# A change to a kernel

A Trainium2 kernel in Tile for eight cores. Each change is traced through the code before it is run; then its result is given, and at the end why.

## The inputs

From the reference program:

~~~python
kernel_name = 'mk_flamingo_gated_d1_seqx_r4_4b00b1'
~~~

The reference program's inputs, by name, type and shape, before any split over the cores:

~~~text
x: bfloat16 [8, 256, 512]
fside_S2_0: bfloat16 [256]
ctx_2048: bfloat16 [8, 256, 512]
g_xattn: bfloat16 [1]
g_ffn: bfloat16 [1]
L0_xattn_k: bfloat16 [32, 512]
L0_ffn_router_w: bfloat16 [512, 8]
L0_ffn_gate_w: bfloat16 [8, 512, 1024]
L0_ffn_up_w: bfloat16 [8, 512, 1024]
L0_ffn_down_w: bfloat16 [8, 1024, 512]
~~~

## The kernel

This version passes the check below.

~~~python
import concourse.bass as bass
import concourse.tile as tile
from concourse import mybir
from concourse.kernels.custom_comms.mesh import tile_mesh_einops_device
F32 = mybir.dt.float32
BF16 = mybir.dt.bfloat16
F16 = mybir.dt.float16
U32 = mybir.dt.uint32
I32 = mybir.dt.int32
ALU = mybir.AluOpType
ACTF = mybir.ActivationFunctionType
AX = mybir.AxisListType
ET = mybir.EngineType
SHARD = ("core_a", "core_b", "hbm")
GROUPS = [list(range(8))]
C = 64
EPS = 1e-5
def input_shard_spec():
    return {
        "x": (None, SHARD, None),
        "ctx_2048": (None, SHARD, None),
        "fside_S2_0": (SHARD,),
        "L0_xattn_k": (SHARD, None),
        "L0_ffn_gate_w": (SHARD, None, None),
        "L0_ffn_up_w": (SHARD, None, None),
        "L0_ffn_down_w": (SHARD, None, None),
    }
def bc(ap, axis, n):
    u = ap.unsqueeze(axis)
    shape = list(u.shape)
    shape[axis] = n
    return u.to_broadcast(shape)
def kernel(tc: tile.TileContext, ins: dict, outs: list) -> None:
    nc = tc.nc
    x, ctx = ins["x"], ins["ctx_2048"]
    kin, skip = ins["L0_xattn_k"], ins["fside_S2_0"]
    rw = ins["L0_ffn_router_w"]
    gw, uw, dw = ins["L0_ffn_gate_w"], ins["L0_ffn_up_w"], ins["L0_ffn_down_w"]
    out = outs[0]
    kpad = nc.dram_tensor("kpad", [1, 256], BF16, kind="Internal")
    with (
        tc.sbuf_pool(name="const", bufs=1) as cp,
        tc.sbuf_pool(name="big", bufs=1) as bp,
        tc.sbuf_pool(name="work", bufs=2) as wp,
    ):
        nc.scalar.preload_act_table(ACTF.Silu)
        zero = cp.tile([1, 128], BF16, name="zero")
        nc.vector.memset(zero[:], 0.0)
        hank = bp.tile([128, 4, 512], BF16, name="hank")
        xt = [bp.tile([128, 512], BF16, name=f"x{t}") for t in range(2)]
        ct = [bp.tile([128, 512], BF16, name=f"c{t}") for t in range(2)]
        gws = bp.tile([128, 4, 1024], BF16, name="gws")
        uws = bp.tile([128, 4, 1024], BF16, name="uws")
        dws = bp.tile([128, 8, 512], BF16, name="dws")
        skt = cp.tile([128, 2], BF16, name="skt")
        gg = cp.tile([128, 2], BF16, name="gg")
        rwb = cp.tile([128, 4, 8], BF16, name="rwb")
        def rows(src, t):
            return src[:, :, :].rearrange("b (t d) l -> t d b l", t=2)[1 - t]
        with tc.manual_schedule(engines={ET.SP}):
            nc.sync.dma_start(out=xt[0][:], in_=rows(x, 0))
            nc.sync.dma_start(
                out=hank[:, 2:4], in_=bass.AP(kin, 2 * 512 - 127, [[1, 128], [512, 2], [1, 512]])
            )
            nc.sync.dma_start(out=ct[0][:], in_=rows(ctx, 0))
            nc.sync.dma_start(out=xt[1][:], in_=rows(x, 1))
            nc.sync.dma_start(out=ct[1][:], in_=rows(ctx, 1))
            nc.sync.dma_start(out=kpad[:, 128:256], in_=kin[0:1, 0:128])
            nc.sync.dma_start(out=kpad[:, 0:128], in_=zero[:])
            nc.sync.dma_start(
                out=hank[:, 1], in_=bass.AP(kin, 512 - 127, [[1, 128], [1, 512]])
            )
            nc.sync.dma_start(
                out=hank[:, 0, 128:512], in_=bass.AP(kin, 1, [[1, 128], [1, 384]])
            )
            nc.sync.dma_start(
                out=rwb[:], in_=rw[:, :].rearrange("(k p) e -> p k e", p=128)
            )
            for t in range(2):
                nc.sync.dma_start(
                    out=skt[:, t : t + 1],
                    in_=bass.AP(skip, 16 * (1 - t), [[1, 16], [0, 8], [1, 1]]),
                )
            nc.sync.dma_start(
                out=gg[:, 0:1], in_=ins["g_xattn"][:].partition_broadcast(128)
            )
            nc.sync.dma_start(
                out=gg[:, 1:2], in_=ins["g_ffn"][:].partition_broadcast(128)
            )
            nc.sync.dma_start(
                out=hank[:, 0, 0:128], in_=bass.AP(kpad, 1, [[1, 128], [1, 128]])
            )
            nc.sync.dma_start(out=gws[:], in_=gw[0].rearrange("(k p) i -> p k i", p=128))
            nc.sync.dma_start(out=uws[:], in_=uw[0].rearrange("(k p) i -> p k i", p=128))
            nc.sync.dma_start(out=dws[:], in_=dw[0].rearrange("(k p) i -> p k i", p=128))
        ones = cp.tile([128, 128], BF16, name="ones")
        onesf = cp.tile([128, 128], F32, name="onesf")
        identb = cp.tile([128, 128], BF16, name="identb")
        identf = cp.tile([128, 128], F32, name="identf")
        identh = cp.tile([128, 128], F16, name="identh")
        flipb = cp.tile([128, 128], BF16, name="flipb")
        mhalf = cp.tile([128, 1], F32, name="mhalf")
        iq = cp.tile([128, 128], F32, name="iq")
        prow = cp.tile([128, 1], F32, name="prow")
        pint = cp.tile([128, 1], I32, name="pint")
        ustrict = cp.tile([128, 128], BF16, name="ustrict")
        slot = cp.tile([128, 512], F16, name="slot")
        iota8 = cp.tile([128, 8], F32, name="iota8")
        def sel(out_, in_, step, base, mult, op):
            nc.gpsimd.affine_select(
                out=out_[:], in_=in_[:], pattern=[[step, 128]], compare_op=op,
                fill=0.0, base=base, channel_multiplier=mult,
            )
        def iota(ap, pattern, mult):
            nc.gpsimd.iota(ap, pattern, base=0, channel_multiplier=mult,
                           allow_small_or_imprecise_dtypes=True)
        x2 = [bp.tile([128, 512], F32, name=f"x2_{t}") for t in range(2)]
        hh = [bp.tile([128, 512], F16, name=f"h_{t}") for t in range(2)]
        mask = [bp.tile([128, 8], BF16, name=f"mask{t}") for t in range(2)]
        xs = [bp.tile([128, 512], F32, name=f"xs{t}") for t in range(2)]
        Pm = [bp.tile([128, 512], F16, name=f"P{t}") for t in range(2)]
        toep = bp.tile([128, 4, 512], BF16, name="toep")
        kva = [bp.tile([128, 4, 2, 512], F16, name=f"kva{t}") for t in range(2)]
        kvb = [bp.tile([128, 4, 2, 512], F16, name=f"kvb{t}") for t in range(2)]
        cT = [bp.tile([128, 4, 128], BF16, name=f"cT{t}") for t in range(2)]
        va = [bp.tile([128, 4, 128], F16, name=f"va{t}") for t in range(2)]
        vb = [bp.tile([128, 4, 128], F16, name=f"vb{t}") for t in range(2)]
        v = [bp.tile([128, 512], F32, name=f"v{t}") for t in range(2)]
        st_a = [bp.tile([128, 6], F32, name=f"st_a{t}") for t in range(2)]
        st_b = [bp.tile([128, 4, 6], F32, name=f"st_b{t}") for t in range(2)]
        tg = cp.tile([128, 2], F32, name="tg")
        rwf = cp.tile([128, 4, 8], F32, name="rwf")
        blk = [cp.tile([128, 128], F32, name=f"blk{t}") for t in range(2)]
        x2T = [bp.tile([128, 4, 128], F32, name=f"x2T{t}") for t in range(2)]
        def norm_coeffs(mv, key):
            ve = bp.tile([128, 1], F32, name=f"ve{key}")
            rs = bp.tile([128, 1], F32, name=f"rs{key}")
            nb = bp.tile([128, 1], F32, name=f"nb{key}")
            nc.gpsimd.tensor_scalar(ve[:], mv[:, 1:2], EPS, None, ALU.add)
            nc.gpsimd.tensor_tensor(rs[:], ve[:], mhalf[:], ALU.pow)
            nc.gpsimd.tensor_tensor(nb[:], mv[:, 0:1], rs[:], ALU.mult)
            nc.gpsimd.tensor_scalar(nb[:], nb[:], -1.0, None, ALU.mult)
            return rs, nb
        with (
            tc.psum_pool(name="mm", bufs=4) as mm,
            tc.psum_pool(name="pt", bufs=2) as pt,
            tc.psum_pool(name="pa", bufs=1) as pa,
            tc.psum_pool(name="pr", bufs=1) as pr,
            tc.manual_schedule(engines={ET.PE, ET.DVE, ET.Activation, ET.Pool}),
        ):
            prods = {}
            def c_transpose(t):
                cps = pt.tile([128, 512], BF16, name="tp")
                for lt in range(4):
                    nc.tensor.transpose(
                        cps[:, lt * 128 : (lt + 1) * 128],
                        ct[t][:, lt * 128 : (lt + 1) * 128], identb[:],
                    )
                nc.scalar.copy(out=cT[t][:].rearrange("p a b -> p (a b)"), in_=cps[:])
            def norm(t):
                mv = bp.tile([128, 2], F32, name=f"mv{t}")
                nc.vector.bn_stats(st_a[t][:], xt[t][:])
                nc.vector.bn_aggr(mv[:], st_a[t][:])
                rs, nb = norm_coeffs(mv, f"a{t}")
                nc.scalar.activation(
                    v[t][:], xt[t][:], ACTF.Identity, bias=nb[:, 0:1], scale=rs[:, 0:1]
                )
            def split(t):
                vps = pt.tile([128, 512], F32, name="tp")
                for lt in range(4):
                    nc.tensor.transpose(
                        vps[:, lt * 128 : (lt + 1) * 128],
                        v[t][:, lt * 128 : (lt + 1) * 128], identf[:],
                    )
                va32 = wp.tile([128, 512], F32, name="va32")
                nc.vector.tensor_scalar(
                    va32[:].bitcast(U32), vps[:].bitcast(U32), 0xFFE00000, None,
                    ALU.bitwise_and,
                )
                nc.scalar.copy(out=va[t][:].rearrange("p a b -> p (a b)"), in_=va32[:])
                nc.vector.tensor_tensor(
                    vb[t][:].rearrange("p a b -> p (a b)"), vps[:], va32[:], ALU.subtract
                )
            def products(t, mt):
                for h2 in range(2):
                    cs = slice(h2 * 64, h2 * 64 + 64)
                    for dst, src in ((kva[t], va[t]), (kvb[t], vb[t])):
                        nc.vector.tensor_tensor(
                            dst[:, mt, h2].rearrange("p (i j b) -> p i j b", i=8, j=8),
                            bc(src[:, mt, cs].rearrange("p (i b) -> p i b", i=8), 2, 8),
                            bc(cT[t][:, mt, cs].rearrange("p (j b) -> p j b", j=8), 1, 8),
                            ALU.mult,
                        )
            def skip_term(t):
                w = wp.tile([128, 512], F32, name="w")
                nc.gpsimd.tensor_tensor(w[:], v[t][:], ct[t][:], ALU.mult)
                sps = pt.tile([128, 512], F32, name="tp")
                nc.tensor.matmul(sps[:], blk[t][:], w[:], start=True, stop=True)
                ss = wp.tile([128, 512], F32, name="ss")
                nc.scalar.copy(out=ss[:], in_=sps[:])
                nc.gpsimd.tensor_tensor(ss[:], ss[:], ct[t][:], ALU.mult)
                nc.gpsimd.tensor_add(out=xs[t][:], in0=ss[:], in1=xt[t][:])
            def flip(h):
                fp = pt.tile([128, 512], F32, name="tp")
                nc.tensor.matmul(fp[:], flipb[:], hank[:, h], start=True, stop=True)
                nc.scalar.copy(out=toep[:, h], in_=fp[:])
            def causal(ap, n):
                nc.gpsimd.affine_select(
                    out=ap, in_=ap, pattern=[[0, n], [1, 128]], compare_op=ALU.is_ge,
                    fill=0.0, base=-127, channel_multiplier=1,
                )
            def gates():
                nc.scalar.activation(tg[:], gg[:], ACTF.Tanh)
                h2p = cp.tile([128, 1], F32, name="h2p")
                nc.vector.tensor_scalar(h2p[:], prow[:], 64.0, 1000.0, ALU.is_ge, ALU.mult)
                nc.vector.tensor_scalar(pint[:], pint[:], 7, None, ALU.bitwise_and)
                pb = cp.tile([128, 1], F32, name="pb")
                nc.vector.tensor_tensor(pb[:], pint[:], h2p[:], ALU.add)
                for t in range(2):
                    sk = cp.tile([128, 1], F32, name=f"sk{t}")
                    nc.vector.tensor_tensor(sk[:], skt[:, t : t + 1], tg[:, 0:1], ALU.mult)
                    nc.vector.tensor_scalar(
                        blk[t][:], iq[:], pb[:, 0:1], sk[:, 0:1], ALU.is_equal, ALU.mult
                    )
                nc.vector.tensor_copy(out=rwf[:], in_=rwb[:])
                rps = pr.tile([128, 512], F32, name="r")
                for k in range(4):
                    nc.tensor.matmul(
                        rps[:, 0:8], onesf[:], rwf[:, k], start=(k == 0), stop=(k == 3)
                    )
                rmean = cp.tile([128, 8], F32, name="rmean")
                nc.vector.tensor_scalar(rmean[:], rps[:, 0:8], 1.0 / 512, None, ALU.mult)
                nc.vector.tensor_tensor(rwf[:], rwf[:], bc(rmean[:], 1, 4), ALU.subtract)
            def conv(t, lt):
                yps = []
                for h2 in range(2):
                    yp = mm.tile([128, 512], F32, name="mm")
                    n = 0
                    for mt in range(lt + 1):
                        d = lt - mt
                        for kv in (kva[t], kvb[t]):
                            nc.tensor.matmul(
                                yp[:], toep[:, 2 - 2 * t + h2, d * 128 : (d + 1) * 128],
                                kv[:, mt, h2], start=(n == 0), stop=(n == 2 * lt + 1),
                            )
                            n += 1
                    yps.append(yp)
                prods[t, lt] = yps
            def prod(t, lt):
                pr_ = wp.tile([128, 8, 2, 64], F32, name="prod")
                for h2 in range(2):
                    cs = slice(h2 * 64, h2 * 64 + 64)
                    nc.vector.tensor_tensor(
                        pr_[:, :, h2, :].rearrange("p i (j b) -> p i j b", j=8),
                        prods[t, lt][h2][:].rearrange("p (i j b) -> p i j b", i=8, j=8),
                        bc(cT[t][:, lt, cs].rearrange("p (i b) -> p i b", i=8), 2, 8),
                        ALU.mult,
                    )
                src, ni = pr_, 8
                if (t, lt) != (1, 3):
                    src, ni = wp.tile([128, 4, 2, 64], F32, name="half"), 4
                    nc.gpsimd.tensor_add(out=src[:], in0=pr_[:, 0:4], in1=pr_[:, 4:8])
                prods[t, lt] = (src, ni)
            def accum(t, lt):
                ls = slice(lt * 128, (lt + 1) * 128)
                src, ni = prods[t, lt]
                A = pa.tile([128, 128], F32, name="A")
                for i in range(ni):
                    nc.tensor.matmul(
                        A[:], src[:, i].rearrange("p a b -> p (a b)"), identf[:],
                        start=(i == 0), stop=(i == ni - 1), is_transpose=True,
                    )
                nc.vector.scalar_tensor_tensor(
                    x2[t][:, ls], A[:], tg[:, 0:1], xs[t][:, ls], ALU.mult, ALU.add
                )
            def stats(t, lt):
                ls = slice(lt * 128, (lt + 1) * 128)
                nc.vector.bn_stats(st_b[t][:, lt], x2[t][:, ls])
                tps = pt.tile([128, 128], F32, name="tp")
                nc.tensor.transpose(tps[:], x2[t][:, ls], identf[:])
                nc.scalar.copy(out=x2T[t][:, lt], in_=tps[:])
            def route(t):
                mv = bp.tile([128, 2], F32, name=f"mvy{t}")
                nc.vector.bn_aggr(mv[:], st_b[t][:].rearrange("p a b -> p (a b)"))
                rs, nb = norm_coeffs(mv, f"b{t}")
                lps = pr.tile([128, 512], F32, name="r")
                for lt in range(4):
                    nc.tensor.matmul(
                        lps[:, 0:8], x2T[t][:, lt], rwf[:, lt],
                        start=(lt == 0), stop=(lt == 3),
                    )
                mx = wp.tile([128, 8], F32, name="mx")
                ix = wp.tile([128, 8], U32, name="ix")
                nc.vector.max(out=mx[:], in_=lps[:, 0:8])
                nc.vector.max_index(out=ix[:], in_max=mx[:], in_values=lps[:, 0:8])
                nc.scalar.activation(
                    hh[t][:], x2[t][:], ACTF.Identity, bias=nb[:, 0:1], scale=rs[:, 0:1]
                )
                nc.vector.tensor_scalar(
                    mask[t][:], iota8[:], ix[:, 0:1], None, ALU.is_equal
                )
                pp = pr.tile([128, 512], F32, name="r")
                if t == 0:
                    nc.tensor.matmul(pp[:, 0:8], ustrict[:], mask[0][:], start=True, stop=True)
                else:
                    nc.tensor.matmul(pp[:, 0:8], ones[:], mask[0][:], start=True, stop=False)
                    nc.tensor.matmul(pp[:, 0:8], ustrict[:], mask[1][:], start=False, stop=True)
                pm = wp.tile([128, 8], F32, name="pm")
                pos = wp.tile([128, 1], F32, name="pos")
                nc.vector.tensor_tensor(pm[:], pp[:, 0:8], mask[t][:], ALU.mult)
                nc.vector.reduce_sum(out=pos[:], in_=pm[:], axis=AX.X)
                val = wp.tile([128, 1], F32, name="val")
                nc.vector.scalar_tensor_tensor(
                    val[:], ix[:, 0:1], float(C), pos[:], ALU.mult, ALU.add
                )
                nov = wp.tile([128, 1], F32, name="nov")
                nc.vector.tensor_scalar(nov[:], pos[:], C - 0.5, None, ALU.is_lt)
                nc.vector.tensor_scalar(
                    Pm[t][:], slot[:], val[:, 0:1], nov[:, 0:1], ALU.is_equal, ALU.mult
                )
            nc.vector.memset(ones[:], 1.0)
            nc.vector.memset(onesf[:], 1.0)
            nc.vector.memset(mhalf[:], -0.5)
            sel(flipb, ones, 1, -127, 1, ALU.is_equal)
            sel(identb, ones, -1, 0, 1, ALU.is_equal)
            sel(identf, onesf, -1, 0, 1, ALU.is_equal)
            norm(0)
            causal(hank[:, 2:4, 0:128], 2)
            c_transpose(0)
            flip(2)
            flip(3)
            split(0)
            products(0, 0)
            iota(iq[:], [[1000, 2], [0, 8], [1, 8]], 0)
            iota(prow[:], [[0, 1]], 1)
            nc.gpsimd.iota(pint[:], [[0, 1]], base=0, channel_multiplier=1)
            conv(0, 0)
            products(0, 1)
            norm(1)
            causal(hank[:, 1:2, 0:128], 1)
            conv(0, 1)
            c_transpose(1)
            prod(0, 0)
            gates()
            skip_term(0)
            products(0, 2)
            conv(0, 2)
            accum(0, 0)
            flip(1)
            flip(0)
            prod(0, 1)
            products(0, 3)
            sel(ustrict, ones, 1, 0, -1, ALU.is_gt)
            iota(iota8[:], [[1, 8]], 0)
            iota(slot[:], [[1, 512]], 0)
            nc.gpsimd.tensor_copy(out=identh[:], in_=identf[:])
            split(1)
            conv(0, 3)
            accum(0, 1)
            stats(0, 0)
            prod(0, 2)
            products(1, 0)
            conv(1, 0)
            accum(0, 2)
            stats(0, 1)
            prod(0, 3)
            products(1, 1)
            skip_term(1)
            conv(1, 1)
            accum(0, 3)
            stats(0, 2)
            prod(1, 0)
            products(1, 2)
            stats(0, 3)
            conv(1, 2)
            route(0)
            accum(1, 0)
            prod(1, 1)
            products(1, 3)
            conv(1, 3)
            accum(1, 1)
            stats(1, 0)
            prod(1, 2)
            accum(1, 2)
            stats(1, 1)
            prod(1, 3)
            accum(1, 3)
            stats(1, 2)
            stats(1, 3)
            route(1)
        hs = bp.tile([128, 8, 4, C], F16, name="hs")
        X = bp.tile([128, 8, 4, C], F16, name="X")
        with tc.psum_pool(name="pd", bufs=1) as pd:
            for kc in range(4):
                hp = pd.tile([128, 512], F32, name=f"hp{kc}")
                for t in range(2):
                    nc.tensor.matmul(
                        hp[:], hh[t][:, kc * 128 : (kc + 1) * 128], Pm[t][:],
                        start=(t == 0), stop=(t == 1),
                    )
                eng = nc.scalar.copy if kc % 2 else nc.vector.tensor_copy
                eng(out=hs[:, :, kc, :], in_=hp[:].rearrange("p (e c) -> p e c", e=8))
            PT = []
            for k in range(4):
                ptp = pd.tile([128, 256], F16, name=f"ptp{k}")
                for t in range(2):
                    nc.tensor.transpose(
                        ptp[:, t * 128 : (t + 1) * 128],
                        Pm[t][:, k::4],
                        identh[:],
                    )
                a = bp.tile([128, 256], BF16, name=f"PT{k}")
                nc.any.tensor_copy(out=a[:], in_=ptp[:])
                PT.append(a)
        flat = "p s k c -> p s (k c)"
        tile_mesh_einops_device(
            tc, X[:].rearrange(flat), hs[:].rearrange(flat),
            rearrange="R P S F -> S P R F", replica_groups=GROUPS,
        )
        ys = bp.tile([128, 4, 512], BF16, name="ys")
        with (
            tc.psum_pool(name="pg", bufs=2) as pg,
            tc.psum_pool(name="pyo", bufs=1) as pyo,
        ):
            Y = [pyo.tile([128, 512], F32, name=f"Y{k}") for k in range(4)]
            for ic in range(8):
                g = pg.tile([128, 512], F32, name="g")
                u = pg.tile([128, 512], F32, name="u")
                for dst, wt in ((g, gws), (u, uws)):
                    for kc in range(4):
                        nc.tensor.matmul(
                            dst[:], wt[:, kc, ic * 128 : (ic + 1) * 128], X[:, :, kc, :],
                            start=(kc == 0), stop=(kc == 3),
                        )
                sg = wp.tile([128, 512], F32, name="sg")
                nc.scalar.activation(sg[:], g[:], ACTF.Silu)
                act = wp.tile([128, 8, C], BF16, name="act")
                nc.vector.tensor_tensor(
                    act[:].rearrange("p a b -> p (a b)"), sg[:], u[:], ALU.mult
                )
                for k in range(4):
                    nc.tensor.matmul(
                        Y[k][:], act[:].rearrange("p a b -> p (a b)")[:, k::4], dws[:, ic, :],
                        start=(ic == 0), stop=(ic == 7),
                    )
            for k in range(4):
                eng = nc.scalar.copy if k % 2 else nc.vector.tensor_copy
                eng(out=ys[:, k, :], in_=Y[k][:])
        yr = bp.tile([128, 4, 512], BF16, name="yr")
        tile_mesh_einops_device(
            tc, yr[:].rearrange("p a b -> p (a b)"), ys[:].rearrange("p a b -> p (a b)"),
            rearrange="R (S p) f -> S (R p) f", replica_groups=GROUPS,
        )
        fin = bp.tile([128, 1024], BF16, name="fin")
        with tc.psum_pool(name="pu", bufs=2) as pu:
            for t in range(2):
                up = pu.tile([128, 512], F32, name="up")
                for k in range(4):
                    nc.tensor.matmul(
                        up[:], PT[k][:, t * 128 : (t + 1) * 128], yr[:, k, :],
                        start=(k == 0), stop=(k == 3),
                    )
                nc.vector.scalar_tensor_tensor(
                    fin[:, t * 512 : (t + 1) * 512], up[:], tg[:, 1:2], x2[t][:],
                    ALU.mult, ALU.add,
                )
        every = bp.tile([128, 8, 1024], BF16, name="every")
        tile_mesh_einops_device(
            tc, every[:], fin[:], repeat="R p f -> S p R f", replica_groups=GROUPS,
        )
        for r in range(8):
            for t in range(2):
                eng = nc.sync if t else nc.scalar
                eng.dma_start(
                    out=out[:, r * 32 + 16 - t * 16 : r * 32 + 32 - t * 16, :].rearrange(
                        "b d l -> d b l"
                    ),
                    in_=every[:, r, t * 512 : (t + 1) * 512],
                )
~~~

## The check

Each version is built for the chip and then run in the instruction-level simulator with its race detector on. The run must end, and the outputs must be finite and agree with the reference within bounds. A version can fail by a data race, a semaphore race, a deadlock, NaN or inf, wrong values, a read of memory that it has not written, or a refusal by the build. The simulator fills memory that was never written with NaN and refuses most reads of bytes that still belong to an earlier tile. Tile gives a tile its slot at its first write; tiles of one tag take their slots in the order in which the code first writes them, while other ready work may be reordered; a deadlock over slots is found when the kernel is built.

## Change 1, to the kernel above

~~~diff
--- before.py
+++ after.py
@@ -13,7 +13,12 @@
 ET = mybir.EngineType
 SHARD = ("core_a", "core_b", "hbm")
 GROUPS = [list(range(8))]
-C = 64
+K = 3
+C = 16 * K
+NS = 8 * C
+CAP = 192
+HC = CAP // 2
+W = 520
 EPS = 1e-5
 def input_shard_spec():
     return {
@@ -104,7 +109,7 @@
         prow = cp.tile([128, 1], F32, name="prow")
         pint = cp.tile([128, 1], I32, name="pint")
         ustrict = cp.tile([128, 128], BF16, name="ustrict")
-        slot = cp.tile([128, 512], F16, name="slot")
+        slot = cp.tile([128, NS], F16, name="slot")
         iota8 = cp.tile([128, 8], F32, name="iota8")
         def sel(out_, in_, step, base, mult, op):
             nc.gpsimd.affine_select(
@@ -118,7 +123,7 @@
         hh = [bp.tile([128, 512], F16, name=f"h_{t}") for t in range(2)]
         mask = [bp.tile([128, 8], BF16, name=f"mask{t}") for t in range(2)]
         xs = [bp.tile([128, 512], F32, name=f"xs{t}") for t in range(2)]
-        Pm = [bp.tile([128, 512], F16, name=f"P{t}") for t in range(2)]
+        Pm = [bp.tile([128, NS], F16, name=f"P{t}") for t in range(2)]
         toep = bp.tile([128, 4, 512], BF16, name="toep")
         kva = [bp.tile([128, 4, 2, 512], F16, name=f"kva{t}") for t in range(2)]
         kvb = [bp.tile([128, 4, 2, 512], F16, name=f"kvb{t}") for t in range(2)]
@@ -131,6 +136,17 @@
         tg = cp.tile([128, 2], F32, name="tg")
         rwf = cp.tile([128, 4, 8], F32, name="rwf")
         blk = [cp.tile([128, 128], F32, name=f"blk{t}") for t in range(2)]
+        hs = [bp.tile([128, K, W], F16, name=f"hs{t}") for t in range(2)]
+        X = [bp.tile([128, K, W], F16, name=f"X{t}") for t in range(2)]
+        OH = [bp.tile([128, K, CAP], F16, name=f"OH{t}") for t in range(2)]
+        OHT = [bp.tile([HC, 2, K * 128], BF16, name=f"OHT{t}") for t in range(2)]
+        PT = [bp.tile([128, K, 128], BF16, name=f"PT{t}") for t in range(2)]
+        xc = [bp.tile([128, 4, CAP], F16, name=f"xc{t}") for t in range(2)]
+        yc = [bp.tile([HC, 2, 512], BF16, name=f"yc{t}") for t in range(2)]
+        ys = [bp.tile([128, K, 512], BF16, name=f"ys{t}") for t in range(2)]
+        yr = [bp.tile([128, K, 512], BF16, name=f"yr{t}") for t in range(2)]
+        fin = [bp.tile([128, 512], BF16, name=f"fin{t}") for t in range(2)]
+        every = [bp.tile([128, 8, 512], BF16, name=f"every{t}") for t in range(2)]
         x2T = [bp.tile([128, 4, 128], F32, name=f"x2T{t}") for t in range(2)]
         def norm_coeffs(mv, key):
             ve = bp.tile([128, 1], F32, name=f"ve{key}")
@@ -138,8 +154,9 @@
             nb = bp.tile([128, 1], F32, name=f"nb{key}")
             nc.gpsimd.tensor_scalar(ve[:], mv[:, 1:2], EPS, None, ALU.add)
             nc.gpsimd.tensor_tensor(rs[:], ve[:], mhalf[:], ALU.pow)
-            nc.gpsimd.tensor_tensor(nb[:], mv[:, 0:1], rs[:], ALU.mult)
-            nc.gpsimd.tensor_scalar(nb[:], nb[:], -1.0, None, ALU.mult)
+            nc.vector.scalar_tensor_tensor(
+                nb[:], mv[:, 0:1], -1.0, rs[:], ALU.mult, ALU.mult
+            )
             return rs, nb
         with (
             tc.psum_pool(name="mm", bufs=4) as mm,
@@ -262,7 +279,6 @@
                     nc.gpsimd.tensor_add(out=src[:], in0=pr_[:, 0:4], in1=pr_[:, 4:8])
                 prods[t, lt] = (src, ni)
             def accum(t, lt):
-                ls = slice(lt * 128, (lt + 1) * 128)
                 src, ni = prods[t, lt]
                 A = pa.tile([128, 128], F32, name="A")
                 for i in range(ni):
@@ -270,41 +286,50 @@
                         A[:], src[:, i].rearrange("p a b -> p (a b)"), identf[:],
                         start=(i == 0), stop=(i == ni - 1), is_transpose=True,
                     )
+                prods[t, lt] = A
+            def resid(t, lt):
+                ls = slice(lt * 128, (lt + 1) * 128)
                 nc.vector.scalar_tensor_tensor(
-                    x2[t][:, ls], A[:], tg[:, 0:1], xs[t][:, ls], ALU.mult, ALU.add
-                )
-            def stats(t, lt):
+                    x2[t][:, ls], prods[t, lt][:], tg[:, 0:1], xs[t][:, ls],
+                    ALU.mult, ALU.add,
+                )
+                nc.vector.bn_stats(st_b[t][:, lt], x2[t][:, ls])
+            def x2_transpose(t, lt):
                 ls = slice(lt * 128, (lt + 1) * 128)
-                nc.vector.bn_stats(st_b[t][:, lt], x2[t][:, ls])
                 tps = pt.tile([128, 128], F32, name="tp")
                 nc.tensor.transpose(tps[:], x2[t][:, ls], identf[:])
                 nc.scalar.copy(out=x2T[t][:, lt], in_=tps[:])
-            def route(t):
+            def logits(t):
+                lps = pr.tile([128, 512], F32, name="r")
+                for lt in range(4):
+                    nc.tensor.matmul(
+                        lps[:, 0:8], x2T[t][:, lt], rwf[:, lt],
+                        start=(lt == 0), stop=(lt == 3),
+                    )
+                prods[t, "l"] = lps
+            def norm2(t):
                 mv = bp.tile([128, 2], F32, name=f"mvy{t}")
                 nc.vector.bn_aggr(mv[:], st_b[t][:].rearrange("p a b -> p (a b)"))
                 rs, nb = norm_coeffs(mv, f"b{t}")
-                lps = pr.tile([128, 512], F32, name="r")
-                for lt in range(4):
-                    nc.tensor.matmul(
-                        lps[:, 0:8], x2T[t][:, lt], rwf[:, lt],
-                        start=(lt == 0), stop=(lt == 3),
-                    )
+                nc.scalar.activation(
+                    hh[t][:], x2[t][:], ACTF.Identity, bias=nb[:, 0:1], scale=rs[:, 0:1]
+                )
+            def choose(t):
+                lps = prods[t, "l"]
                 mx = wp.tile([128, 8], F32, name="mx")
                 ix = wp.tile([128, 8], U32, name="ix")
                 nc.vector.max(out=mx[:], in_=lps[:, 0:8])
                 nc.vector.max_index(out=ix[:], in_max=mx[:], in_values=lps[:, 0:8])
-                nc.scalar.activation(
-                    hh[t][:], x2[t][:], ACTF.Identity, bias=nb[:, 0:1], scale=rs[:, 0:1]
-                )
                 nc.vector.tensor_scalar(
                     mask[t][:], iota8[:], ix[:, 0:1], None, ALU.is_equal
                 )
+                prods[t, "ix"] = ix
+            def rank(t):
                 pp = pr.tile([128, 512], F32, name="r")
-                if t == 0:
-                    nc.tensor.matmul(pp[:, 0:8], ustrict[:], mask[0][:], start=True, stop=True)
-                else:
-                    nc.tensor.matmul(pp[:, 0:8], ones[:], mask[0][:], start=True, stop=False)
-                    nc.tensor.matmul(pp[:, 0:8], ustrict[:], mask[1][:], start=False, stop=True)
+                nc.tensor.matmul(pp[:, 0:8], ustrict[:], mask[t][:], start=True, stop=True)
+                prods[t, "pp"] = pp
+            def place(t):
+                pp, ix = prods[t, "pp"], prods[t, "ix"]
                 pm = wp.tile([128, 8], F32, name="pm")
                 pos = wp.tile([128, 1], F32, name="pos")
                 nc.vector.tensor_tensor(pm[:], pp[:, 0:8], mask[t][:], ALU.mult)
@@ -318,162 +343,247 @@
                 nc.vector.tensor_scalar(
                     Pm[t][:], slot[:], val[:, 0:1], nov[:, 0:1], ALU.is_equal, ALU.mult
                 )
+            def dispatch(t):
+                vp = pr.tile([128, 512], F32, name="r")
+                for k in range(K):
+                    hp = mm.tile([128, 512], F32, name="mm")
+                    nc.tensor.matmul(hp[:], Pm[t][:, k::K], hh[t][:], start=True, stop=True)
+                    nc.tensor.matmul(
+                        vp[:, k : k + 1], Pm[t][:, k::K], ones[:, 0:1], start=True, stop=True
+                    )
+                    eng = nc.vector.tensor_copy if k == 1 else nc.scalar.copy
+                    eng(out=hs[t][:, k, 0:512], in_=hp[:])
+                nc.vector.tensor_copy(out=hs[t][:, :, 512], in_=vp[:, 0:K])
+                flat = "p k c -> p (k c)"
+                tile_mesh_einops_device(
+                    tc, X[t][:].rearrange(flat), hs[t][:].rearrange(flat),
+                    rearrange="R (S p) f -> S (R p) f", replica_groups=GROUPS,
+                )
+            def inverse(t):
+                ptp = pt.tile([128, K, 128], F16, name="tp")
+                for k in range(K):
+                    nc.tensor.transpose(ptp[:, k], Pm[t][:, k::K], identh[:])
+                nc.scalar.copy(out=PT[t][:], in_=ptp[:])
+            def compact(t):
+                pp = pr.tile([128, 512], F32, name="r")
+                nc.tensor.matmul(
+                    pp[:, 0:K], ustrict[:], X[t][:, :, 512], start=True, stop=False
+                )
+                for k in range(1, K):
+                    nc.tensor.matmul(
+                        pp[:, k:K], ones[:], X[t][:, 0 : K - k, 512],
+                        start=False, stop=(k == K - 1),
+                    )
+                rp = wp.tile([128, K], F32, name="rp")
+                vf = wp.tile([128, K], F32, name="vf")
+                nc.vector.tensor_copy(out=vf[:], in_=X[t][:, :, 512])
+                nc.vector.tensor_copy(out=rp[:], in_=pp[:, 0:K])
+                for k in range(K):
+                    nc.vector.tensor_scalar(
+                        OH[t][:, k], slot[:, 0:CAP], rp[:, k : k + 1], vf[:, k : k + 1],
+                        ALU.is_equal, ALU.mult,
+                    )
+                for c in range(2):
+                    xp = mm.tile([128, 2, CAP], F32, name="mm")
+                    for j in range(2):
+                        kc = 2 * c + j
+                        for k in range(K):
+                            nc.tensor.matmul(
+                                xp[:, j], X[t][:, k, kc * 128 : (kc + 1) * 128], OH[t][:, k],
+                                start=(k == 0), stop=(k == K - 1),
+                            )
+                    eng = nc.vector.tensor_copy if c else nc.scalar.copy
+                    eng(out=xc[t][:, 2 * c : 2 * c + 2], in_=xp[:])
+            def expand_prep(t):
+                for c in range(2):
+                    op = pt.tile([HC, K * 128], F16, name="tp")
+                    for k in range(K):
+                        nc.tensor.transpose(
+                            op[:, k * 128 : (k + 1) * 128],
+                            OH[t][:, k, c * HC : (c + 1) * HC], identh[:],
+                        )
+                    eng = nc.vector.tensor_copy if c else nc.scalar.copy
+                    eng(out=OHT[t][:, c], in_=op[:])
+            acts = {}
+            def gate_up(t, ic):
+                gu = mm.tile([128, 2, CAP], F32, name="mm")
+                for n, wt in enumerate((gws, uws)):
+                    for kc in range(4):
+                        nc.tensor.matmul(
+                            gu[:, n], wt[:, kc, ic * 128 : (ic + 1) * 128], xc[t][:, kc],
+                            start=(kc == 0), stop=(kc == 3),
+                        )
+                sg = wp.tile([128, CAP], F32, name="sg")
+                nc.scalar.activation(sg[:], gu[:, 0], ACTF.Silu)
+                act = wp.tile([128, CAP], BF16, name="act", bufs=3)
+                nc.vector.tensor_tensor(act[:], sg[:], gu[:, 1], ALU.mult)
+                acts[t, ic] = act
+            def down(t, ic):
+                if ic == 0:
+                    acts[t] = [mm.tile([HC, 512], F32, name="mm") for _ in range(2)]
+                for c in range(2):
+                    nc.tensor.matmul(
+                        acts[t][c][:], acts[t, ic][:, c * HC : (c + 1) * HC], dws[:, ic],
+                        start=(ic == 0), stop=(ic == 7),
+                    )
+            def expand(t):
+                for c in range(2):
+                    eng = nc.vector.tensor_copy if c else nc.scalar.copy
+                    eng(out=yc[t][:, c], in_=acts[t][c][:])
+                for k in range(K):
+                    yp = mm.tile([128, 512], F32, name="mm")
+                    for c in range(2):
+                        nc.tensor.matmul(
+                            yp[:], OHT[t][:, c, k * 128 : (k + 1) * 128], yc[t][:, c],
+                            start=(c == 0), stop=(c == 1),
+                        )
+                    eng = nc.vector.tensor_copy if k == 1 else nc.scalar.copy
+                    eng(out=ys[t][:, k], in_=yp[:])
+                flat = "p k c -> p (k c)"
+                tile_mesh_einops_device(
+                    tc, yr[t][:].rearrange(flat), ys[t][:].rearrange(flat),
+                    rearrange="R (S p) f -> S (R p) f", replica_groups=GROUPS,
+                )
+            def finish(t):
+                up = mm.tile([128, 512], F32, name="mm")
+                for k in range(K):
+                    nc.tensor.matmul(
+                        up[:], PT[t][:, k], yr[t][:, k], start=(k == 0), stop=(k == K - 1)
+                    )
+                nc.vector.scalar_tensor_tensor(
+                    fin[t][:], up[:], tg[:, 1:2], x2[t][:], ALU.mult, ALU.add
+                )
+                tile_mesh_einops_device(
+                    tc, every[t][:], fin[t][:], repeat="R p f -> S p R f",
+                    replica_groups=GROUPS,
+                )
+                for r in range(8):
+                    lo = r * 32 + 16 - t * 16
+                    nc.sync.dma_start(
+                        out=out[:, lo : lo + 16, :].rearrange("b d l -> d b l"),
+                        in_=every[t][:, r],
+                    )
+            def warm(n):
+                wps = mm.tile([128, 512], F32, name="mm")
+                for _ in range(n):
+                    nc.tensor.matmul(wps[:], ones[:], wz[:], start=True, stop=True)
             nc.vector.memset(ones[:], 1.0)
+            wz = cp.tile([128, 512], BF16, name="wz")
+            nc.vector.memset(wz[:], 0.0)
             nc.vector.memset(onesf[:], 1.0)
             nc.vector.memset(mhalf[:], -0.5)
+            warm(6)
             sel(flipb, ones, 1, -127, 1, ALU.is_equal)
             sel(identb, ones, -1, 0, 1, ALU.is_equal)
             sel(identf, onesf, -1, 0, 1, ALU.is_equal)
             norm(0)
+            c_transpose(0)
+            warm(2)
             causal(hank[:, 2:4, 0:128], 2)
-            c_transpose(0)
             flip(2)
             flip(3)
             split(0)
-            products(0, 0)
             iota(iq[:], [[1000, 2], [0, 8], [1, 8]], 0)
             iota(prow[:], [[0, 1]], 1)
             nc.gpsimd.iota(pint[:], [[0, 1]], base=0, channel_multiplier=1)
+            products(0, 0)
+            products(0, 1)
             conv(0, 0)
-            products(0, 1)
-            norm(1)
-            causal(hank[:, 1:2, 0:128], 1)
             conv(0, 1)
             c_transpose(1)
             prod(0, 0)
+            norm(1)
+            products(0, 2)
+            conv(0, 2)
+            causal(hank[:, 1:2, 0:128], 1)
             gates()
             skip_term(0)
-            products(0, 2)
-            conv(0, 2)
+            prod(0, 1)
             accum(0, 0)
+            split(1)
+            products(0, 3)
+            conv(0, 3)
+            sel(ustrict, ones, 1, 0, -1, ALU.is_gt)
+            iota(iota8[:], [[1, 8]], 0)
+            iota(slot[:], [[1, NS]], 0)
+            nc.gpsimd.tensor_copy(out=identh[:], in_=identf[:])
+            prod(0, 2)
+            resid(0, 0)
+            accum(0, 1)
             flip(1)
             flip(0)
-            prod(0, 1)
-            products(0, 3)
-            sel(ustrict, ones, 1, 0, -1, ALU.is_gt)
-            iota(iota8[:], [[1, 8]], 0)
-            iota(slot[:], [[1, 512]], 0)
-            nc.gpsimd.tensor_copy(out=identh[:], in_=identf[:])
-            split(1)
-            conv(0, 3)
-            accum(0, 1)
-            stats(0, 0)
-            prod(0, 2)
             products(1, 0)
             conv(1, 0)
+            x2_transpose(0, 0)
+            prod(0, 3)
+            resid(0, 1)
             accum(0, 2)
-            stats(0, 1)
-            prod(0, 3)
             products(1, 1)
-            skip_term(1)
             conv(1, 1)
+            x2_transpose(0, 1)
+            resid(0, 2)
             accum(0, 3)
-            stats(0, 2)
             prod(1, 0)
             products(1, 2)
-            stats(0, 3)
+            resid(0, 3)
             conv(1, 2)
-            route(0)
+            skip_term(1)
+            x2_transpose(0, 2)
+            x2_transpose(0, 3)
+            logits(0)
             accum(1, 0)
             prod(1, 1)
+            norm2(0)
+            choose(0)
             products(1, 3)
+            rank(0)
+            place(0)
             conv(1, 3)
+            resid(1, 0)
             accum(1, 1)
-            stats(1, 0)
             prod(1, 2)
+            dispatch(0)
+            x2_transpose(1, 0)
+            resid(1, 1)
             accum(1, 2)
-            stats(1, 1)
+            x2_transpose(1, 1)
             prod(1, 3)
+            inverse(0)
+            resid(1, 2)
+            compact(0)
             accum(1, 3)
-            stats(1, 2)
-            stats(1, 3)
-            route(1)
-        hs = bp.tile([128, 8, 4, C], F16, name="hs")
-        X = bp.tile([128, 8, 4, C], F16, name="X")
-        with tc.psum_pool(name="pd", bufs=1) as pd:
-            for kc in range(4):
-                hp = pd.tile([128, 512], F32, name=f"hp{kc}")
-                for t in range(2):
-                    nc.tensor.matmul(
-                        hp[:], hh[t][:, kc * 128 : (kc + 1) * 128], Pm[t][:],
-                        start=(t == 0), stop=(t == 1),
-                    )
-                eng = nc.scalar.copy if kc % 2 else nc.vector.tensor_copy
-                eng(out=hs[:, :, kc, :], in_=hp[:].rearrange("p (e c) -> p e c", e=8))
-            PT = []
-            for k in range(4):
-                ptp = pd.tile([128, 256], F16, name=f"ptp{k}")
-                for t in range(2):
-                    nc.tensor.transpose(
-                        ptp[:, t * 128 : (t + 1) * 128],
-                        Pm[t][:, k::4],
-                        identh[:],
-                    )
-                a = bp.tile([128, 256], BF16, name=f"PT{k}")
-                nc.any.tensor_copy(out=a[:], in_=ptp[:])
-                PT.append(a)
-        flat = "p s k c -> p s (k c)"
-        tile_mesh_einops_device(
-            tc, X[:].rearrange(flat), hs[:].rearrange(flat),
-            rearrange="R P S F -> S P R F", replica_groups=GROUPS,
-        )
-        ys = bp.tile([128, 4, 512], BF16, name="ys")
-        with (
-            tc.psum_pool(name="pg", bufs=2) as pg,
-            tc.psum_pool(name="pyo", bufs=1) as pyo,
-        ):
-            Y = [pyo.tile([128, 512], F32, name=f"Y{k}") for k in range(4)]
+            x2_transpose(1, 2)
+            gate_up(0, 0)
+            resid(1, 3)
+            gate_up(0, 1)
+            x2_transpose(1, 3)
+            logits(1)
+            norm2(1)
+            choose(1)
+            down(0, 0)
+            rank(1)
+            gate_up(0, 2)
+            place(1)
+            down(0, 1)
+            gate_up(0, 3)
+            dispatch(1)
+            down(0, 2)
+            expand_prep(0)
+            for ic in range(4, 8):
+                gate_up(0, ic)
+                down(0, ic - 1)
+            inverse(1)
+            down(0, 7)
+            expand(0)
+            compact(1)
             for ic in range(8):
-                g = pg.tile([128, 512], F32, name="g")
-                u = pg.tile([128, 512], F32, name="u")
-                for dst, wt in ((g, gws), (u, uws)):
-                    for kc in range(4):
-                        nc.tensor.matmul(
-                            dst[:], wt[:, kc, ic * 128 : (ic + 1) * 128], X[:, :, kc, :],
-                            start=(kc == 0), stop=(kc == 3),
-                        )
-                sg = wp.tile([128, 512], F32, name="sg")
-                nc.scalar.activation(sg[:], g[:], ACTF.Silu)
-                act = wp.tile([128, 8, C], BF16, name="act")
-                nc.vector.tensor_tensor(
-                    act[:].rearrange("p a b -> p (a b)"), sg[:], u[:], ALU.mult
-                )
-                for k in range(4):
-                    nc.tensor.matmul(
-                        Y[k][:], act[:].rearrange("p a b -> p (a b)")[:, k::4], dws[:, ic, :],
-                        start=(ic == 0), stop=(ic == 7),
-                    )
-            for k in range(4):
-                eng = nc.scalar.copy if k % 2 else nc.vector.tensor_copy
-                eng(out=ys[:, k, :], in_=Y[k][:])
-        yr = bp.tile([128, 4, 512], BF16, name="yr")
-        tile_mesh_einops_device(
-            tc, yr[:].rearrange("p a b -> p (a b)"), ys[:].rearrange("p a b -> p (a b)"),
-            rearrange="R (S p) f -> S (R p) f", replica_groups=GROUPS,
-        )
-        fin = bp.tile([128, 1024], BF16, name="fin")
-        with tc.psum_pool(name="pu", bufs=2) as pu:
-            for t in range(2):
-                up = pu.tile([128, 512], F32, name="up")
-                for k in range(4):
-                    nc.tensor.matmul(
-                        up[:], PT[k][:, t * 128 : (t + 1) * 128], yr[:, k, :],
-                        start=(k == 0), stop=(k == 3),
-                    )
-                nc.vector.scalar_tensor_tensor(
-                    fin[:, t * 512 : (t + 1) * 512], up[:], tg[:, 1:2], x2[t][:],
-                    ALU.mult, ALU.add,
-                )
-        every = bp.tile([128, 8, 1024], BF16, name="every")
-        tile_mesh_einops_device(
-            tc, every[:], fin[:], repeat="R p f -> S p R f", replica_groups=GROUPS,
-        )
-        for r in range(8):
-            for t in range(2):
-                eng = nc.sync if t else nc.scalar
-                eng.dma_start(
-                    out=out[:, r * 32 + 16 - t * 16 : r * 32 + 32 - t * 16, :].rearrange(
-                        "b d l -> d b l"
-                    ),
-                    in_=every[:, r, t * 512 : (t + 1) * 512],
-                )
+                gate_up(1, ic)
+                if ic:
+                    down(1, ic - 1)
+                if ic == 2:
+                    expand_prep(1)
+                if ic == 5:
+                    finish(0)
+            down(1, 7)
+            expand(1)
+            finish(1)
~~~

### Trace

1. Hunks in order.
 - Constants: C goes 64 to 48; new K=3, NS=384, CAP=192, HC=96, W=520.
 - `slot` and `Pm` shrink to 384 columns.
 - New `big` tiles per t: hs, X [128,3,520], OH, OHT, PT, xc, yc, ys, yr, fin, every.
 - `norm_coeffs`: nb moves from Pool to DVE.
 - `accum` is split into accum/resid; `stats` and `route` into x2_transpose, logits, norm2, choose, rank, place.
 - New dispatch, inverse, compact, expand_prep, gate_up, down, expand, finish, warm use tags "mm" (4), "tp" (2), "r" (1), "act" (3).
 - The call order changes, and the old tail with pools pd, pg, pyo, pu goes. Three mesh calls become six, now inside `manual_schedule`.

2. nb. `scalar_tensor_tensor(nb, mv[:,0:1], -1.0, rs, mult, mult)` gives -mean*rs, the old value. All operands are SBUF [128,1] F32. DVE waits on Pool's `rs`. In norm(1) the Pool work ahead of ve is prod(0,0)'s half add, whose DVE source is earlier on DVE. No cycle.

3. Does pa (one slot) lock up now that A outlives accum? Order: accum(0,0), resid(0,0), accum(0,1); resid(0,1), accum(0,2); resid(0,2), accum(0,3); resid(0,3), accum(1,0); resid(1,0), accum(1,1); resid(1,1), accum(1,2); resid(1,2), accum(1,3); resid(1,3). Every resid precedes the next accum, so the slot always frees. The "half" tag (2): prod(0,2)'s half follows accum(0,0), and prod(0,3)'s follows accum(0,1). Free.

4. Tag "r" (one slot): rps ends at rmean; lps(0) ends at choose(0), before rank(0); pp ends at place(0), before dispatch(0)'s vp; vp is copied before compact(0); lps(1) comes after; rank(1), place(1), dispatch(1), compact(1) follow singly. No overlap.

5. Tag "mm" (four slots).
 - The warm tiles have no readers and release after PE.
 - conv(0,0) and conv(0,1) fill four; prod(0,0) precedes conv(0,2), prod(0,1) precedes conv(0,3), prod(0,2) precedes conv(1,0), and so on to prod(1,1) before conv(1,3).
 - dispatch(0) follows prod(1,2), so two slots serve three hp in turn.
 - After down(0,0) two banks are pinned by acts[0]. Gate_up and dispatch(1) rotate in the other two, each reader issued before the next writer needs it.
 - expand(0) copies the pinned pair, then yp.
 - finish(0) at ic=5 has acts[1] pinned, plus gu and up: four at most.
 - act (3): two live at most, with down(t,ic-1) following gate_up(t,ic). Closed.

6. Placement. val = ix*48+pos, with pos<47.5. `Pm[t][:, k::K]` column j is slot 3j+k, so expert e owns j=16e..16e+15. hp[j] is the token row for that slot. `R (S p) f -> S (R p) f` with p=16 sends rows 16e.. to core e. The rank now counts within one t, and expert buffers are per t, so dropping the `ones` matmul over mask[0] is consistent.

7. Compaction for K=3. Start writes pp[:,0:3] = strict prefix over rows. k=1 adds total(X[0]), total(X[1]) to columns 1, 2; k=2 adds total(X[0]) to column 2. Column 2 gets totals 0 and 1: the right rank. The bits stay set from the start matmul, so these add. In vp and xp a later start clears bits of a closed group, not data; the Trainium skill's PSUM page says only bits are cleared.

8. Do capacities drop tokens? 48 per (core, expert, t) against a mean of 16; 192 per (expert, t) against a mean of 128. For roughly balanced routing both are far out. The data are not printed, so some value risk remains.

9. Shapes. xp and gu are [128,2,192] F32 = 1536 B, within a bank. down: lhsT act [128,96], rhs dws [128,512], out [96,512]. The OHT transposes write [96,128] F16, unit step, even runs. yp: contraction over 96, out [128,512]. PT: [slot, token]; up = PT^T yr summed over k. ys row (R p) returns to core R and lands at 16e+p, matching PT's row j. Legal and consistent. Mixed F16/BF16 matmuls already occur as toep with kva.

10. First writers. `wz` is memset before warm(6); ones too. iota8, slot, ustrict and identh are made before choose(0), place(0), inverse(0). blk and tg come from gates before skip_term(0). xs[1] comes from skip_term(1), before resid(1,0). All found.

11. Are all bytes of hs written? Writers: `eng(out=hs[t][:, k, 0:512], in_=hp[:])` for k=0,1,2 and `nc.vector.tensor_copy(out=hs[t][:, :, 512], ...)`. Per k that is columns 0..512, or 513 of W=520. Columns 513..519 have no writer: no memset on hs appears anywhere. Flat, that is 513..519, 1033..1039 and 1553..1559 per partition.
 Who reads them? `tile_mesh_einops_device(tc, X[t][:].rearrange(flat), hs[t][:].rearrange(flat), ...)` takes the full 1560 elements per partition. So the first dispatch moves 21 unwritten F16 values per partition, 42 B. These hold the simulator's NaN.

12. Does the padding reach arithmetic? compact reads X at 0:512 and 512 only; OH depends on 512. So the outputs stay clean, and only the transfer itself touches NaN. Whether the mesh helper trims the pad is not printed, but it gets one flat contiguous operand. The check lists a read of unwritten memory as a failure in itself.

13. Space. The big pool was about 96 KB of retained tiles, plus 57 KB new; work about 28 KB and const about 6 KB give near 188 KB, below the 208 KB usable by a wide margin. The mesh's own buffers and engines are not shown.

14. Weighing. Slot order, algebra and operand shapes close. The one certain defect on every schedule is the dispatch of hs columns 513..519, met at dispatch(0) before any output. The forecast is a refused read of never-written memory there; NaN reported on the way is the near alternative, and a pass follows only if the transfer goes unchecked. Capacity overflow and helper ordering rank behind.

Verdict before the run: it reads memory that it has not written, or goes out of bounds (chance of passing: 33 in 100).

### Result

The version read memory that it had not written, or went out of bounds.

~~~text
concourse.bass_interp.WorkerFailure: Worker process crashed during simulation: 1 (exit code 1), 2 (exit code 1), 3 (exit code 1), 4 (exit code 1), 6 (exit code 1), 8 (exit code 1)
Worker 1 raised RuntimeError: Attempt to read data for sbuf tensor hs0_182 (id: 62) accessed memory that's partially uninitialized
(The other workers' errors are in this exception's `raised`, and on stderr.)
~~~

## Trying a fix

Step 11 found this fault. The message's `hs0_182` is `hs[0]`, whose columns 513 to 519 of each k have no writer although `dispatch(0)` sends all `W = 520`. The tile `hs[1]` has the same gap, so both pads need a first write.

~~~diff
--- before.py
+++ after.py
@@ -473,4 +473,6 @@
             nc.vector.memset(onesf[:], 1.0)
             nc.vector.memset(mhalf[:], -0.5)
+            for t in range(2):
+                nc.vector.memset(hs[t][:, :, 513:W], 0.0)
             warm(6)
             sel(flipb, ones, 1, -127, 1, ALU.is_equal)
~~~

The two memsets fill 21 values per partition in each tile, and the copies in `dispatch` write columns 0 to 512, so every element sent has a writer. The added writes touch no other bytes and need no new space, and they wait for nothing. The remaining risk is what the first fault hid: the later mesh calls, the capacities of 48 and 192, and the bounds on the values. Chance of passing: 73 in 100.

The patched version passed the check.

The pass confirms that the transfers now find every `hs` byte written, and that no later fault the check tests for was waiting; the patched version was not run on a chip. It does not show how near the routing comes to 48 or 192. The patch cures the fault and keeps `W = 520` and the whole change. It gives up only two small DVE writes, placed ahead of `norm(0)`.

## Why change 1 failed

The deciding rule is the check's own: a read of memory that the version has not written can fail it, even where no arithmetic uses the value. Before the change `hs` was [128, 8, 4, C] with no padding, and the four copies into `hs[:, :, kc, :]` wrote all of it before the transfer took it.

On a chip (not run) the old padding would carry stale bytes, but `compact` reads X only at `kc * 128 : (kc + 1) * 128`, at `0 : K - k, 512` and at `512`. The padding reaches no arithmetic, so by the code only the checker objects.

The trace in hindsight. The forecast was right, and step 11 decided it. Step 12 left open whether the mesh helper trims the padding, which is not printed; the failing run shows that unwritten bytes were read. It also settles step 14's choice between a refused read and NaN. Step 8 rested on a guess of roughly balanced routing, and step 13 left out the helper's buffers; the failing run stopped too early to test step 8, but it reached the simulation, so its build had found room for the tiles. The patched version, with the same K and CAP, passed, so neither capacity nor helper ordering, which step 14 ranked behind, fails the check.

To carry over. When a tile is padded for a transfer that takes the whole tile, count its written columns against its width; padding that no later arithmetic uses still needs a writer before the transfer reads it.
